# A change to a kernel

A Trainium2 kernel in raw Bass. Each change is traced through the code before it is run; then its result is given, and at the end why.

## The inputs

From the reference program:

~~~python
kernel_name = 'mk_xattn_seq_d1_seqx_r2_9a43aa'
~~~

The reference program's inputs, by name, type and shape:

~~~text
x: float32 [8, 512, 1024]
ctx_2048: float32 [8, 512, 1024]
mask_Bx1xSxS2_ff0: float32 [8, 1, 512, 512]
L0_xattn_Wq: float32 [1024, 1024]
L0_xattn_bq: float32 [1024]
L0_xattn_Wk: float32 [1024, 256]
L0_xattn_bk: float32 [256]
L0_xattn_Wv: float32 [1024, 256]
L0_xattn_bv: float32 [256]
L0_xattn_Wo: float32 [1024, 1024]
L0_xattn_bo: float32 [1024]
L0_xattn_gamma: float32 [1024]
L0_xattn_beta: float32 [1024]
~~~

## The kernel

This version passes the check below. Parts that the changes do not touch are left out, as marked.

~~~python
from contextlib import ExitStack
import concourse.bass as bass
from concourse import mybir
F32 = mybir.dt.float32
F32R = mybir.dt.float32r
ALU = mybir.AluOpType
ACT = mybir.ActivationFunctionType
P = 128
# ... lines 9 to 14 stand in the diff
        at.append((pos, len(at), entry))
    more = not (last and g == 7)
    mixed = 32 - HEAD - TAIL
    inner = 16 - HEAD - TAIL
    p2_at = list(range(HEAD)) + [HEAD + (mixed * (n + 1)) // (inner + 1) - 1 for n in range(inner)] + \
        list(range(32 - TAIL, 32))
    p1_at = [pos for pos in range(32) if pos not in p2_at]
    for i, x in enumerate(p2_at):
        put(x, "p2", i)
    if more:
        put(-0.5, "load_stack")
# ... lines 26 to 37 stand in the diff
        for j in range(2):
# ... lines 39 to 46 stand in the diff
            put(14.6 + 4 * st, "mask_turn", st)
# ... lines 48 to 55 stand in the diff
            x = first + gap * d
            put(x, "x_turn", src, d)
            if d + 2 < 8:
# ... lines 59 to 110 stand in the diff
    KV = wk.shape[1]
    HD = 32
    NG = KV // HD
    GH = D // KV
    KD = D // P
    LT, ST = L // P, S // P
    SCALE = float(HD) ** -0.5
    EPS = 1e-6
    NB = B
    assert (L, S, GH * HD, NG, KD) == (512, 512, P, 8, 8)
# ... lines 121 to 158 stand in the diff
        def sem(name):
            return stack.enter_context(nc.semaphore(name))
        def dram(name, shape, dt):
            return nc.dram_tensor(name, shape, dt, kind="Internal").ap()
        q_hi_d = dram("q_hi_d", [NB * NG, P, L], F32)
        q_lo_d = dram("q_lo_d", [NB * NG, P, L], F32)
        k_hi_d = dram("k_hi_d", [NB * 2, P, S], F32)
        k_lo_d = dram("k_lo_d", [NB * 2, P, S], F32)
        o_d = dram("o_d", [NB * NG, P, L], F32)
        r_d = dram("r_d", [NB * NG, GH, L], F32)
        ri_d = dram("ri_d", [NB * NG, GH, L], F32)
        w_hi = sb("w_hi", [P, KD, D + 2 * KV], F32R)
        w_lo = sb("w_lo", [P, KD, D + 2 * KV], F32R)
        xT_hi = sb("xT_hi", [P, KD, L], F32R)
        xT_lo = sb("xT_lo", [P, KD, L], F32R)
        x_raw = sb("x_raw", [P, 2, L], F32)
        ident = sb("ident", [P, P], F32)
        ones = sb("ones", [P, HD], F32)
        bq_c = sb("bq_c", [P, NG], F32)
        bq_s = sb("bq_s", [P, NG], F32)
        bkv_c = sb("bkv_c", [P, 4], F32)
        eps_c = sb("eps_c", [P, 1], F32)
        row_max = sb("row_max", [P, 4 * GH], F32)
        shift = sb("shift", [P, 2 * 4 * GH], F32R)
        shift_rows = sb("shift_rows", [2 * 4 * GH, P], F32R)
        vT_sb = sb("vT_sb", [P, 2, S], F32)
# ... lines 185 to 187 left out
        with ExitStack() as first_part:
            def sb1(name, shape, dt):
                return sb(name, shape, dt, first_part)
            mask_l = sb1("mask_l", [P, LT, S], F32)
            mask_s = sb1("mask_s", [P, ST, L], F32)
            probs = sb1("probs", [P, 8, L], F32)
            q_stack = [sb1(f"q_stack{i}", [98, GH, L], F32R) for i in range(2)]
            k_stack = [sb1(f"k_stack{i}", [98, S], F32R) for i in range(2)]
            v_sb = sb1("v_sb", [P, ST, KV], F32)
            part = sb1("part", [P, L], F32)
# ... lines 198 to 205 left out
        bo_b = sb("bo_b", [P, D], F32)
        gamma_b = sb("gamma_b", [P, D], F32)
        beta_b = sb("beta_b", [P, D], F32)
        stats = sb("stats", [P, 2, 6], F32)
        mean_var = sb("mean_var", [P, 2], F32)
# ... lines 211 to 217 stand in the diff
        bias_scaled = sem("bias_scaled")
        w_in = [sem(f"w_in{i}") for i in range(8)]
        w_hi_done, w_lo_done = sem("w_hi_done"), sem("w_lo_done")
# ... lines 221 to 226 stand in the diff
        mask_in = sem("mask_in")
        stack_in = sem("stack_in")
        p1_done, max_done = sem("p1_done"), sem("max_done")
        neg_hi, neg_lo = sem("neg_hi"), sem("neg_lo")
        shift_in = sem("shift_in")
        p2_done, masked, exp_done = sem("p2_done"), sem("masked"), sem("exp_done")
        pv_done = sem("pv_done")
        acc_done, sum_done = sem("acc_done"), sem("sum_done")
        o_out, r_out, out_stored = sem("o_out"), sem("r_out"), sem("out_stored")
        wo_in = [sem("wo_in0"), sem("wo_in1")]
        wo_hi_done, wo_lo_done = sem("wo_hi_done"), sem("wo_lo_done")
        r_in, r_done, ri_stored = sem("r_in"), sem("r_done"), sem("ri_stored")
        rows_in = sem("rows_in")
        o_in = [sem(f"o_in{i}") for i in range(4)]
        normed, on_hi, on_lo = sem("normed"), sem("on_hi"), sem("on_lo")
        res_in = [sem("res_in0"), sem("res_in1")]
        res_bo = sem("res_bo")
        y_full, y_added = sem("y_full"), sem("y_added")
        y_stat, y_mv, y_std, y_rstd, y_cen = (sem(n) for n in ("y_stat", "y_mv", "y_std", "y_rstd", "y_cen"))
        z_done = sem("z_done")
        z_stored = [sem("z_stored0"), sem("z_stored1")]
# ... lines 248 to 252 left out
        def wait(eng, s, value):
            if not (isinstance(value, int) and value <= 0):
                eng.wait_ge(s, value)
# ... lines 256 to 259 left out
        def walk(eng, do):
# ... lines 261 to 265 left out
            with eng.Fori(1, NB - 1) as t:
                for g in range(NG):
                    for e in STEPS[g]:
                        do(t, g, e)
            for g in range(NG):
                for e in LAST[g]:
                    do(NB - 1, g, e)
        def group(t, g):
            return NG * t + g
        def first(t, g):
# ... lines 276 to 295 stand in the diff
            cut = NG * (NB - 1)
            r = (a[0:cut] if part == 0 else a[cut:NG * NB]).rearrange("g h l -> (g h l)")
            return r.rearrange("(p f) -> p f", p=P)
        def halves(odd):
            if odd:
                return w_hi[:, :, D:D + 512], w_lo[:, :, D:D + 512]
            return xT_hi[:, :, :], xT_lo[:, :, :]
        block = stack.enter_context(nc.Block())
        @block.sync
        def _(sp):
            def w_piece(n):
                if n < 16:
# ... lines 308 to 330 stand in the diff
                elif kind == "load_mask":
                    wait(sp, max_done, 128 * (t + 1))
                    sp.dma_start(mask_l[:, :, :], mask[t + 1, 0].rearrange("(a p) s -> p a s", p=P))\
                      .then_inc(mask_in, 16)
                elif kind == "split" and e[1] not in (2, 3) and not made_before(t, e):
                    m, nt = e[1], t - e[2]
                    sp.wait_ge(part_lo_done, split_no(nt, m))
                    hi_dst, lo_dst = (k_hi_d, k_lo_d) if m < 2 else (q_hi_d, q_lo_d)
                    row = 2 * (nt + 1) + m if m < 2 else NG * (nt + 1) + m - 4
                    sp.dma_start(hi_dst[row], part_hi[:, :].bitcast(F32)).then_inc(qk_stored, 16)
                    sp.dma_start(lo_dst[row], part[:, :]).then_inc(qk_stored, 16)
                elif kind == "load_stack":
                    G = group(t, g) + 1
                    b = (g + 1) % 2
                    nt, ng = (t, g + 1) if g + 1 < NG else (t + 1, 0)
                    counts = 16 * (G - 1), 32 * split_no(nt - 1, 4 + ng)
                    counted_ahead(sp, *counts)
                    wait(sp, p2_done, counts[0])
                    wait(sp, qk_stored, counts[1])
                    q_hi, q_lo = (a[G].rearrange("(h d) l -> d h l", h=GH) for a in (q_hi_d, q_lo_d))
                    kr = 2 * nt + ng // 4
                    k0 = HD * (ng % 4)
                    k_hi, k_lo = (a[kr][k0:k0 + HD, :] for a in (k_hi_d, k_lo_d))
                    for i, (q, k) in enumerate(((q_hi, k_hi), (q_lo, k_hi), (q_hi, k_lo))):
                        sp.dma_start(k_stack[b][HD * i:HD * (i + 1), :].bitcast(F32), k).then_inc(stack_in, 16)
                        sp.dma_start(q_stack[b][HD * i:HD * (i + 1), :, :].bitcast(F32), q).then_inc(stack_in, 16)
# ... lines 357 to 363 stand in the diff
                elif kind == "out_before" and not first(t, g):
                    store_o(group(t, g) - 1)
                elif kind == "sums_out_before" and not first(t, g):
                    store_r(group(t, g) - 1)
                elif kind == "wo_hi_lo":
# ... lines 369 to 371 left out
                    sp.dma_start(x_raw[:, n % 2, :], wo[(n // 2) * P:(n // 2 + 1) * P,
                                                        (n % 2) * 512:(n % 2 + 1) * 512]).then_inc(wo_in[n % 2], 16)
                elif kind == "recip":
                    sp.wait_ge(out_stored, 32 * NG * (NB - 1))
# ... lines 376 to 378 left out
            def store_o(G):
                sp.wait_ge(o_out, G + 1)
                sp.dma_start(o_d[G], out_sb[:, :]).then_inc(out_stored, 16)
            def store_r(G):
                sp.wait_ge(r_out, G + 1)
                sp.dma_start(r_d[G], out_sb[0:P:HD, :]).then_inc(out_stored, 16)
# ... lines 385 to 387 left out
            sp.wait_ge(out_stored, 32 * NG * NB)
# ... lines 389 to 392 left out
            def load_o(b, g):
                n = NG * b + g
                wait(sp, on_lo, n - 3)
# ... lines 396 to 399 left out
            def load_res(b, lt):
                T = LT * b + lt
                wait(sp, y_added, 2 * (T - 1))
# ... lines 403 to 436 left out
            sp.wait_ge(z_stored[0], 16 * 2 * NB)
            sp.wait_ge(z_stored[1], 16 * 2 * NB)
        @block.gpsimd
        def _(pool):
            nc.gpsimd.memset(ident[:, :], 0.0).then_inc(consts_ready, 1)
            nc.gpsimd.memset(ones[:, :], 1.0).then_inc(consts_ready, 1)
            nc.gpsimd.memset(eps_c[:, :], EPS).then_inc(consts_ready, 1)
            for i in range(2):
                pool.wait_ge(consts_ready, 3 + i)
                nc.gpsimd.memset(k_stack[i][96:98, :].bitcast(F32), 1.0).then_inc(consts_ready, 1)
# ... lines 447 to 449 left out
            def do(t, g, e):
                kind = e[0]
                if kind == "split" and e[1] not in (2, 3) and not made_before(t, e):
                    pool.wait_ge(part_hi_done, split_no(t - e[2], e[1]))
                    nc.gpsimd.tensor_tensor(part[:, :], part[:, :], part_hi[:, :].bitcast(F32), ALU.subtract)\
                      .then_inc(part_lo_done, 1)
                elif kind == "p2" and e[1] >= 4:
                    i = e[1]
                    G = group(t, g)
                    st, h = i // 4, i % 4
                    if st == 1 and h == 0:
                        wait(pool, sum_done, G)
                    if st >= 2:
                        pool.wait_ge(acc_done, 12 * G + 4 * (st - 2) + h + 1)
                    pool.wait_ge(exp_done, 16 * G + i + 1)
                    nc.gpsimd.tensor_tensor(acc[:, h, :], probs[:, h, :] if st == 1 else acc[:, h, :],
                                            probs[:, 4 * (st % 2) + h, :], ALU.add).then_inc(acc_done, 1)
                elif kind == "wo_hi_lo":
                    n = e[1]
                    pool.wait_ge(wo_hi_done, n + 1)
                    k, c = n // 2, (n % 2) * 512
                    nc.gpsimd.tensor_tensor(w_lo[:, k, c:c + 512], x_raw[:, n % 2, :],
                                            w_hi[:, k, c:c + 512].bitcast(F32), ALU.subtract).then_inc(wo_lo_done, 1)
            walk(pool, do)
            def lo(b, g, odd):
                n = NG * b + g
                _, d_lo = halves(odd)
                d_hi, _ = halves(odd)
                pool.wait_ge(on_hi, n + 1)
                nc.gpsimd.tensor_tensor(d_lo[:, g, :], o_raw[:, g % 4, :], d_hi[:, g, :].bitcast(F32),
                                        ALU.subtract).then_inc(on_lo, 1)
# ... lines 481 to 488 left out
            def batch_rows(b, odd, more):
                for lt in range(LT):
# ... lines 491 to 493 left out
                        lo(b + 1, 2 * lt + 1, 1 - odd)
            with pool.Fori(0, NB // 2 - 1) as p:
                batch_rows(2 * p, 0, True)
                batch_rows(2 * p + 1, 1, True)
            batch_rows(NB - 2, 0, True)
# ... lines 499 to 552 stand in the diff
                    act.wait_ge(masked, n + 1)
# ... lines 554 to 560 stand in the diff
                    out_r(group(t, g) - 1)
                elif kind == "wo_hi_lo":
# ... lines 563 to 569 stand in the diff
                wait(act, out_stored, 32 * G)
                nc.scalar.activation(out_sb[:, :], O_ps[:, :], ACT.Copy).then_inc(o_out, 1)
            def out_r(G):
                act.wait_ge(sum_done, G + 1)
                act.wait_ge(out_stored, 32 * G + 16)
                nc.scalar.activation(out_sb[:, :], R_ps[:, :], ACT.Copy).then_inc(r_out, 1)
            walk(act, do)
            out_o(NB * NG - 1)
            out_r(NB * NG - 1)
            def hi(b, g, odd):
                n = NG * b + g
                d_hi, _ = halves(odd)
                act.wait_ge(normed, n + 1)
                wait(act, y_full, 8 * (b - 1) if not (isinstance(b, int) and b == 0) else 0)
                nc.scalar.activation(d_hi[:, g, :], o_raw[:, g % 4, :], ACT.Copy).then_inc(on_hi, 1)
            def root(b, lt):
                T = LT * b + lt
                act.wait_ge(y_mv, T + 1)
                nc.scalar.activation(std[:, :], mean_var[:, 1:2], ACT.Sqrt, bias=eps_c[:, :]).then_inc(y_std, 1)
# ... lines 589 to 597 left out
            batch_rows(1, 1, True)
            with act.Fori(1, NB // 2 - 1) as p:
                batch_rows(2 * p, 0, True)
                batch_rows(2 * p + 1, 1, True)
            batch_rows(NB - 2, 0, True)
# ... lines 603 to 621 stand in the diff
                    h, lt = i // 4, i % 4
                    if i == 0:
                        dve.wait_ge(mask_in, 16 * (t + 2) if g == 7 else 16 * (t + 1))
# ... lines 625 to 631 stand in the diff
                    G = group(t, g) + 1
# ... lines 633 to 639 stand in the diff
                                                   in1=shift[:, 0:16].bitcast(F32), op0=ALU.mult, op1=ALU.subtract)\
                      .then_inc(neg_lo, 1)
                elif kind == "p2":
                    i = e[1]
# ... lines 644 to 652 stand in the diff
                    nc.vector.reciprocal(sums[:, 0:EARLY], sums[:, 0:EARLY]).then_inc(r_done, 1)
            walk(dve, do)
            dve.wait_ge(r_in, 32)
            nc.vector.reciprocal(sums[:, EARLY:], sums[:, EARLY:]).then_inc(r_done, 1)
            def norm(b, g):
# ... lines 658 to 663 left out
            def rows(b, lt):
# ... lines 665 to 667 left out
                for c in range(2):
                    dve.wait_ge(y_full, 2 * T + c + 1)
                    nc.vector.tensor_tensor(y_sb[:, i, c * 512:(c + 1) * 512], Y[2 * i + c][:, :],
                                            x_res[:, i, c * 512:(c + 1) * 512], ALU.add).then_inc(y_added, 1)
# ... lines 672 to 678 left out
                wait(dve, z_stored[i], 16 * (2 * b + lt // 2))
                nc.vector.scalar_tensor_tensor(out=z_sb[:, i, :], in0=y_sb[:, i, :], scalar=mean_var[:, 0:1],
                                               in1=gamma_b[:, :], op0=ALU.subtract, op1=ALU.mult).then_inc(y_cen, 1)
# ... lines 682 to 685 left out
                nc.vector.scalar_tensor_tensor(out=z_sb[:, i, :], in0=z_sb[:, i, :], scalar=rstd[:, :],
                                               in1=beta_b[:, :], op0=ALU.mult, op1=ALU.add).then_inc(z_done, 1)
# ... lines 688 to 694 left out
            with dve.Fori(1, NB - 1) as b:
                batch_rows(b, True)
            batch_rows(NB - 1, False)
        @block.tensor
        def _(pe):
            pe.wait_ge(consts_ready, 6)
            def do(t, g, e):
# ... lines 702 to 807 stand in the diff
                pe.wait_ge(on_lo, NG * (b + 1))
                for lt in range(LT):
                    T = LT * b + lt
                    i = lt % 2
                    for c in range(2):
                        if isinstance(b, int) and b == 0 and lt < 2:
                            pe.wait_ge(exp_done, 16 * NG * NB)
                            pe.wait_ge(max_done, 16 * NG * NB)
                        else:
                            pe.wait_ge(y_added, 2 * (T - 2) + c + 1)
                        for k in range(KD):
                            for n, (o, w) in enumerate(((d_hi, w_lo), (d_lo, w_hi), (d_hi, w_hi))):
                                mm = nc.tensor.matmul(Y[2 * i + c][:, :], o[:, k, lt * P:(lt + 1) * P],
                                                      w[:, k, c * 512:(c + 1) * 512],
                                                      start=(k == 0 and n == 0), stop=(k == KD - 1 and n == 2))
                        mm.then_inc(y_full, 1)
# ... lines 824 to 830 left out
def kernel(**inputs):
# ... lines 832 to 837 left out
    for name in _INS:
        a = _np.ascontiguousarray(inputs[name])
        arrays[f"in_{name}_dram"] = a
        args.append(nc.dram_tensor(f"in_{name}_dram", a.shape, _mybir.dt.from_np(a.dtype), kind="ExternalInput").ap())
    shape = inputs["x"].shape
    args.append(nc.dram_tensor("out_0_dram", shape, _mybir.dt.float32, kind="ExternalOutput").ap())
# ... lines 844 to 846 left out
~~~

## The check

Each version is built for the chip and then run in the instruction-level simulator with its race detector on. The run must end, and the outputs must be finite and agree with the reference within bounds. A version can fail by a data race, a semaphore race, a deadlock, NaN or inf, wrong values, a read of memory that it has not written, or a refusal by the build. The simulator fills memory that was never written with NaN and refuses most reads of bytes that still belong to an earlier tile.

## Change 1, to the kernel above

~~~diff
--- before.py
+++ after.py
@@ -9,6 +9,15 @@
 LOWEST = -3.4028234e38
 HEAD, TAIL = 5, 7
 FILL = 8
+PROJECT = {1: range(24, 60), 2: range(60, 96), 4: range(120, 162), 5: range(162, 204),
+           6: range(204, 246), 7: range(246, 288)}
+def places(count):
+    return [2.2 + 29.3 * n / (count - FILL) for n in range(count - FILL)] + [31.8] * FILL
+def finished(g):
+    if g in PROJECT:
+        at = places(len(PROJECT[g]))
+        return [(n // 24, at[n - PROJECT[g][0]]) for n in PROJECT[g] if n % 24 == 23]
+    return []
 def timeline(g, project, last):
     at = []
     def put(pos, *entry):
@@ -26,12 +35,12 @@
         for i, x in enumerate(p1_at):
             put(x, "p1", i)
         put(p1_at[-1] + 0.4, "shift_neg")
-        put(p2_at[-TAIL] + 0.6, "shift_turn")
-        put(p2_at[-TAIL + 1] + 0.6, "shift_out")
+        put(p2_at[-TAIL] + SHIFT[0], "shift_turn")
+        put(p2_at[-TAIL] + SHIFT[1], "shift_out")
     put(p2_at[1] + 0.1, "pv_before")
     put(p2_at[2] + 0.1, "out_before")
     put(p2_at[3] + 0.1, "sums_before")
-    put(p2_at[7] + 0.1, "sums_out_before")
+    put(p2_at[3] + 3.1, "sums_out_before")
     for st in range(3):
         put(p2_at[4 * st + 5] + 0.1, "pv", st)
     if g == 0:
@@ -39,8 +48,8 @@
             put(1.3 + j, "v_turn", j)
             put(2.2 + j, "v_out", j)
         for st in (2, 3):
-            put(6.6 + 2 * (st - 2), "mask_turn", st)
-            put(7.6 + 2 * (st - 2), "mask_out", st)
+            put(p2_at[3] + 3.6 + 2 * (st - 2), "mask_turn", st)
+            put(p2_at[3] + 4.5 + 2 * (st - 2), "mask_out", st)
     if g == 7 and more:
         put(-0.7, "load_mask")
         for st in (0, 1):
@@ -48,8 +57,8 @@
             put(16.6 + 4 * st, "mask_out", st)
     if project and g in (0, 3):
         src = g // 3
-        first = 11.0 if g == 0 else 3.0
-        gap = (31.0 - first - 1) / 8
+        first = 4.0 if g == 0 else 2.0
+        gap = (31.0 - first - 2) / 8
         for d in range(2):
             put(-0.4, "x_load", src, d)
         for d in range(8):
@@ -59,52 +68,72 @@
                 put(x + 0.01, "x_load", src, d + 2)
             put(x + 1.0, "x_hi", src, d)
             put(x + 1.5, "x_lo", src, d)
-    if project and g in (1, 2, 4, 5, 6, 7):
-        m = 2 * (g - 1) if g < 3 else 4 + 2 * (g - 4)
-        where = []
-        for pos in range(2, 32):
-            alone = pos < HEAD or pos >= 32 - TAIL
-            where += [pos + 0.5] * (2 if alone else 1)
-        where += [31.8] * FILL
-        where = sorted(where + where[HEAD:48])[:48] if len(where) < 48 else where[:24] + where[-24:]
-        for n in range(0, 48, 2):
-            put(where[n], "mm", m + n // 24, n % 24, n % 24 + 2)
-        put(where[23] + 0.7, "keep", m, 0)
-        put(where[23] + 1.4, "split", m, 0)
-    if g in (2, 3, 5, 6, 7, 0) and (project or g == 0):
-        m = {2: 1, 3: 3, 5: 5, 6: 7, 7: 9, 0: 11}[g]
-        back = 1 if g == 0 else 0
-        put(0.6, "keep", m, back)
-        put(1.2, "split", m, back)
+            put(min(x + 3.6, 31.8), "mm", 4 * src, 3 * d, 3 * d + 3)
+    if project and g in PROJECT:
+        where, steps = places(len(PROJECT[g])), PROJECT[g]
+        for n in range(0, len(steps), 2):
+            put(where[n], "mm", steps[n] // 24, steps[n] % 24, steps[n] % 24 + 2)
+    for m, x in ([(4 * (g // 3), 31.8)] if g in (0, 3) else finished(g)):
+        if project and x < 30:
+            put(x + 0.7, "keep", m, 0)
+            put(x + 1.4, "split", m, 0)
+    pg = (g - 1) % 8
+    for m, x in ([(4 * (pg // 3), 31.8)] if pg in (0, 3) else finished(pg)):
+        if (project or g == 0) and x >= 30:
+            put(0.6, "keep", m, 1 if g == 0 else 0)
+            put(1.2, "split", m, 1 if g == 0 else 0)
     if last and g in (1, 2, 3, 4):
         for n in range(4):
             put(4.5 + 7 * n, "wo_hi_lo", 4 * (g - 1) + n)
     if last and g == 5:
         put(3.5, "recip", 0)
-    return [e for _, _, e in sorted(at, key=lambda x: (x[0], x[1]))]
+    return with_banks([e for _, _, e in sorted(at, key=lambda x: (x[0], x[1]))])
+SHIFT = (0.6, 1.6)
+def with_banks(entries):
+    got, seen = [], []
+    for e in entries:
+        if e[0] in ("p1", "p2"):
+            n = len(seen)
+            got.append((e[0], e[1], n % 4, seen[n - 4] if n >= 4 else None))
+            seen.append((e[0], e[1]))
+        else:
+            got.append(e)
+    return got
 def prologue():
-    at = []
+    at = [("x_load", 0, 0), ("x_load", 0, 1)] + [("w_load", k) for k in range(8)]
+    at.append(("biases",))
     for src in range(2):
-        at += [("x_load", src, 0), ("x_load", src, 1)]
+        if src == 1:
+            at += [("x_load", src, 0), ("x_load", src, 1)]
         for d in range(8):
+            if src == 0:
+                at += [("w_split", d), ("w_load", d + 8)]
             at.append(("x_turn", src, d))
             if d + 2 < 8:
                 at.append(("x_load", src, d + 2))
             at += [("x_hi", src, d), ("x_lo", src, d)]
+            if d > 0:
+                at.append(("mm", 4 * src, 3 * d - 3, 3 * d))
+        at.append(("mm", 4 * src, 21, 24))
         if src == 0:
             at.append(("load_mask",))
-        for m in (range(4) if src == 0 else range(4, 12)):
+            for k in range(8, 24):
+                at.append(("w_split", k))
+                if k + 8 < 24:
+                    at.append(("w_load", k + 8))
+        at += [("keep", 4 * src, 0), ("split", 4 * src, 0)]
+        if src == 1:
+            at.append(("load_stack",))
+        for m in (range(1, 4) if src == 0 else range(5, 12)):
             at.append(("mm", m, 0, 24))
             at += [("keep", m, 0), ("split", m, 0)]
-            if m == 4:
-                at.append(("load_stack",))
             if m in (5, 6):
                 at += [("mask_turn", m - 5), ("mask_out", m - 5)]
-            if m >= 7:
-                at += [("p1", i) for i in range(4 * (m - 7), min(4 * (m - 6), 16))]
-            if m == 10:
+            if m >= 6:
+                at += [("p1", i) for i in range(4 * (m - 6), min(4 * (m - 5), 16))]
+            if m == 9:
                 at += [("shift_neg",), ("shift_turn",), ("shift_out",)]
-    return at
+    return with_banks(at)
 def attention_kernel(nc, x, ctx, mask, wq, bq, wk, bk, wv, bv, wo, bo, gamma, beta, out):
     B, L, D = x.shape
     S = ctx.shape[1]
@@ -121,38 +150,24 @@
     STEPS = [timeline(g, True, False) for g in range(NG)]
     LAST = [timeline(g, False, True) for g in range(NG)]
     FIRST = prologue()
-    def uses(entries, bank):
-        got = []
-        for e in entries:
-            if e[0] == "x_turn" and e[2] % 2 == bank:
-                got.append(e)
-            if bank == 0 and e[0] == "mm" and e[2] == 0:
-                got.append(("mm", e[1]))
-            if bank == 1 and e[0] in ("v_turn", "mask_turn"):
-                got.append(e)
-        return got
-    def spare1(steps):
+    def uses(steps, c):
         got = []
         for g, step in enumerate(steps):
             for e in step:
-                if e[0] == "shift_turn":
-                    got.append(("shift_turn", g))
-                else:
-                    got += uses([e], 1)
+                if c < 2 and e[0] == "mm" and e[2] == 0 and e[1] % 2 == c:
+                    got.append(("mm", e[1]))
+                elif c == 1 and e[0] in ("x_turn", "v_turn") or c == 2 and e[0] == "mask_turn":
+                    got.append(e)
+                elif c == 2 and e[0] == "shift_turn":
+                    got.append((e[0], g if len(steps) > 1 else NG - 1))
         return got
-    BODY0 = [u for step in STEPS for u in uses(step, 0)]
-    FIRST0 = uses(FIRST, 0)
-    BODY1, LAST1 = spare1(STEPS), spare1(LAST)
-    FIRST1 = [("shift_turn", NG - 1) if e[0] == "shift_turn" else e
-              for e in FIRST if e[0] == "shift_turn" or uses([e], 1)]
-    assert len(BODY0) == len(FIRST0) == 20
-    def use0(t, key):
-        return FIRST0.index(key) + 1 if isinstance(t, int) and t < 0 else 20 * (t + 1) + BODY0.index(key) + 1
-    def use1(t, key):
+    FIRST_USES = [uses([FIRST], c) for c in range(3)]
+    BODY_USES = [uses(STEPS, c) for c in range(3)]
+    def use(t, c, key):
         if isinstance(t, int) and t < 0:
-            return FIRST1.index(key) + 1
-        order = LAST1 if isinstance(t, int) and t == NB - 1 else BODY1
-        return len(FIRST1) + len(BODY1) * t + order.index(key) + 1
+            return FIRST_USES[c].index(key) + 1
+        order = uses(LAST, c) if isinstance(t, int) and t == NB - 1 else BODY_USES[c]
+        return len(FIRST_USES[c]) + len(BODY_USES[c]) * t + order.index(key) + 1
     with ExitStack() as stack:
         def sb(name, shape, dt, where=stack):
             return where.enter_context(nc.sbuf_tensor(name, shape, dt))
@@ -211,7 +226,7 @@
         std = sb("std", [P, 1], F32)
         rstd = sb("rstd", [P, 1], F32)
         bank = [stack.enter_context(nc.psum_tensor(f"bank{i}", [P, 512], F32)) for i in range(8)]
-        S1, S2, O_ps, R_ps, C = bank[0:2], bank[2:4], bank[4], bank[5], bank[6:8]
+        S, O_ps, R_ps, C = bank[0:4], bank[4], bank[5], bank[6:8]
         Y = bank[0:4]
         consts_ready = sem("consts_ready")
         biases_in = sem("biases_in")
@@ -221,6 +236,7 @@
         x_in = [sem("x_in0"), sem("x_in1")]
         c_full = [sem("c_full0"), sem("c_full1")]
         c_free = [sem("c_free0"), sem("c_free1")]
+        turn_done, turn_out = sem("turn_done"), sem("turn_out")
         x_hi_done = sem("x_hi_done")
         part_hi_done, part_lo_done = sem("part_hi_done"), sem("part_lo_done")
         qk_stored = sem("qk_stored")
@@ -276,20 +292,17 @@
             return isinstance(t, int) and t == 0 and g == 0
         def made_before(t, e):
             return isinstance(t, int) and t == 0 and e[2] == 1
-        def use_c(t, c, key):
-            return use0(t, key) if c == 0 else use1(t, key)
         def use_of_turn(t, src, d):
             if d >= 2:
-                return use_c(t, d % 2, ("x_turn", src, d - 2))
+                return use(t, 1, ("x_turn", src, d - 2))
             if src == 1:
-                return use_c(t, d % 2, ("x_turn", 0, d + 6))
+                return use(t, 1, ("x_turn", 0, d + 6))
             if isinstance(t, int) and t < 0:
                 return 0
-            return use_c(t - 1, d % 2, ("x_turn", 1, d + 6))
+            return use(t - 1, 1, ("x_turn", 1, d + 6))
         def mask_use(t, st):
-            if st < 2:
-                return use1(t - 1, ("mask_turn", st))
-            return use1(t, ("mask_turn", st))
+            return use(t - 1 if st < 2 else t, 2, ("mask_turn", st))
+        W_ORDER = list(range(16, 24)) + list(range(16))
         def w_place(n):
             return (n // 2, (n % 2) * 512) if n < 16 else (n - 16, D)
         def rows_of(a, part):
@@ -308,23 +321,22 @@
                     return [(slice(0, 512), wq[(n // 2) * P:(n // 2 + 1) * P, (n % 2) * 512:(n % 2 + 1) * 512])]
                 k = n - 16
                 return [(slice(0, KV), wk[k * P:(k + 1) * P, :]), (slice(KV, 2 * KV), wv[k * P:(k + 1) * P, :])]
-            order = list(range(16, 24)) + list(range(16))
-            for k, n in enumerate(order):
-                if k >= 8:
-                    sp.wait_ge(w_lo_done, k - 7)
-                for cols, src in w_piece(n):
-                    sp.dma_start(probs[:, k % 8, cols], src).then_inc(w_in[k % 8], 16)
-                if k == 0:
+            def do(t, g, e):
+                kind = e[0]
+                if kind == "w_load":
+                    k = e[1]
+                    wait(sp, w_lo_done, k - 7)
+                    for cols, src in w_piece(W_ORDER[k]):
+                        sp.dma_start(probs[:, k % 8, cols], src).then_inc(w_in[k % 8], 16)
+                elif kind == "biases":
                     with nc.allow_non_contiguous_dma(reason="bias columns, once"):
                         sp.dma_start(bq_c[:, :], bq.rearrange("(g p) -> p g", p=P)).then_inc(biases_in, 16)
                         sp.dma_start(bkv_c[:, 0:2], bk.rearrange("(g p) -> p g", p=P)).then_inc(biases_in, 16)
                         sp.dma_start(bkv_c[:, 2:4], bv.rearrange("(g p) -> p g", p=P)).then_inc(biases_in, 16)
-            def do(t, g, e):
-                kind = e[0]
-                if kind == "x_load":
+                elif kind == "x_load":
                     src, d = e[1], e[2]
                     before = use_of_turn(t, src, d)
-                    wait(sp, c_full[d % 2], before)
+                    wait(sp, c_full[1], before)
                     dram_in = (ctx, x)[src][t + 1].rearrange("(a p) d -> p a d", p=P)[:, :, d * P:(d + 1) * P]
                     sp.dma_start(x_raw[:, d % 2, :].rearrange("p (a d) -> p a d", a=LT), dram_in)\
                       .then_inc(x_in[d % 2], 16)
@@ -357,7 +369,7 @@
                 elif kind == "shift_out":
                     G = group(t, g) + 1
                     b = (g + 1) % 2
-                    wait(sp, c_free[1], use1(t, ("shift_turn", g)))
+                    wait(sp, turn_out, use(t, 2, ("shift_turn", g)))
                     for r in range(2):
                         sp.dma_start(q_stack[b][96 + r:97 + r, :, :].bitcast(F32),
                                      shift_rows[16 * r:16 * (r + 1), :].bitcast(F32)).then_inc(shift_in, 16)
@@ -499,54 +511,55 @@
             batch_rows(NB - 1, 1, False)
         @block.scalar
         def _(act):
-            order = list(range(16, 24)) + list(range(16))
-            count = [0] * 8
-            for k, n in enumerate(order):
-                count[k % 8] += 32 if n >= 16 else 16
-                act.wait_ge(w_in[k % 8], count[k % 8])
-                d, c = w_place(n)
-                nc.scalar.activation(w_hi[:, d, c:c + 512], probs[:, k % 8, :], ACT.Copy).then_inc(w_hi_done, 1)
-            act.wait_ge(biases_in, 48)
-            nc.scalar.mul(bq_s[:, :], bq_c[:, :], SCALE).then_inc(bias_scaled, 1)
-            act.wait_ge(bias_scaled, 1)
             def do(t, g, e):
                 kind = e[0]
-                if kind == "x_hi":
+                if kind == "w_split":
+                    k = e[1]
+                    n = W_ORDER[k]
+                    act.wait_ge(w_in[k % 8], 32 + 16 * (k // 8))
+                    d, c = w_place(n)
+                    nc.scalar.activation(w_hi[:, d, c:c + 512], probs[:, k % 8, :], ACT.Copy).then_inc(w_hi_done, 1)
+                elif kind == "biases":
+                    act.wait_ge(biases_in, 48)
+                    nc.scalar.mul(bq_s[:, :], bq_c[:, :], SCALE).then_inc(bias_scaled, 1)
+                    act.wait_ge(bias_scaled, 1)
+                elif kind == "x_hi":
                     src, d = e[1], e[2]
-                    act.wait_ge(c_full[d % 2], use_c(t, d % 2, ("x_turn", src, d)))
-                    nc.scalar.activation(xT_hi[:, d, :], C[d % 2][:, :], ACT.Copy).then_inc(x_hi_done, 1)
+                    act.wait_ge(c_full[1], use(t, 1, ("x_turn", src, d)))
+                    nc.scalar.activation(xT_hi[:, d, :], C[1][:, :], ACT.Copy).then_inc(x_hi_done, 1)
                 elif kind == "keep" and not made_before(t, e):
                     m, nt = e[1], t - e[2]
-                    act.wait_ge(c_full[0], use0(nt, ("mm", m)))
+                    c = m % 2
+                    act.wait_ge(c_full[c], use(nt, c, ("mm", m)))
                     if m in (2, 3):
-                        nc.scalar.activation(vT_sb[:, m - 2, :], C[0][:, :], ACT.Identity, bias=bkv_c[:, m:m + 1])\
-                          .then_inc(c_free[0], 1)
+                        nc.scalar.activation(vT_sb[:, m - 2, :], C[c][:, :], ACT.Identity, bias=bkv_c[:, m:m + 1])\
+                          .then_inc(c_free[c], 1)
                     else:
                         wait(act, qk_stored, 32 * (split_no(nt, m) - 1))
                         scale, bias = (1.0, bkv_c[:, m:m + 1]) if m < 2 else (SCALE, bq_s[:, m - 4:m - 3])
-                        nc.scalar.activation(part[:, :], C[0][:, :], ACT.Identity, scale=scale, bias=bias)\
-                          .then_inc(c_free[0], 1)
+                        nc.scalar.activation(part[:, :], C[c][:, :], ACT.Identity, scale=scale, bias=bias)\
+                          .then_inc(c_free[c], 1)
                 elif kind == "split" and e[1] not in (2, 3) and not made_before(t, e):
-                    act.wait_ge(c_free[0], use0(t - e[2], ("mm", e[1])))
+                    act.wait_ge(c_free[e[1] % 2], use(t - e[2], e[1] % 2, ("mm", e[1])))
                     nc.scalar.activation(part_hi[:, :], part[:, :], ACT.Copy).then_inc(part_hi_done, 1)
                 elif kind == "v_out":
                     j = e[1]
-                    act.wait_ge(c_full[1], use1(t, ("v_turn", j)))
+                    act.wait_ge(c_full[1], use(t, 1, ("v_turn", j)))
                     wait(act, pv_done, 4 * NG * t)
                     nc.scalar.activation(v_sb[:, :, j * P:(j + 1) * P],
                                          C[1][:, :].rearrange("p (s d) -> p s d", s=ST), ACT.Copy)\
                       .then_inc(c_free[1], 1)
                 elif kind == "mask_out":
                     st = e[1]
-                    act.wait_ge(c_full[1], use1(t, ("mask_turn", st)))
+                    act.wait_ge(turn_done, use(t, 2, ("mask_turn", st)))
                     nt = t + 1 if g == 7 else t
                     wait(act, masked, 128 * nt - 16 + 4 * st + 4 if not (isinstance(nt, int) and nt == 0) else 0)
-                    nc.scalar.activation(mask_s[:, st, :], C[1][:, :], ACT.Copy).then_inc(c_free[1], 1)
+                    nc.scalar.activation(mask_s[:, st, :], R_ps[:, :], ACT.Copy).then_inc(turn_out, 1)
                 elif kind == "shift_out":
                     G = group(t, g) + 1
-                    act.wait_ge(c_full[1], use1(t, ("shift_turn", g)))
+                    act.wait_ge(turn_done, use(t, 2, ("shift_turn", g)))
                     wait(act, shift_in, 32 * G)
-                    nc.scalar.activation(shift_rows[:, :], C[1][0:32, 0:P], ACT.Copy).then_inc(c_free[1], 1)
+                    nc.scalar.activation(shift_rows[:, :], R_ps[0:32, 0:P], ACT.Copy).then_inc(turn_out, 1)
                 elif kind == "p2":
                     i = e[1]
                     n = 16 * group(t, g) + i
@@ -554,7 +567,7 @@
                     wait(act, pv_done, 4 * group(t, g) + i // 4 - 1)
                     st, h = i // 4, i % 4
                     wait(act, acc_done, 12 * group(t, g) + (h - 7, h - 3, h + 1, h + 1)[st])
-                    nc.scalar.activation(probs[:, i % 8, :], S2[i % 2][:, :], ACT.Exp).then_inc(exp_done, 1)
+                    nc.scalar.activation(probs[:, i % 8, :], S[e[2]][:, :], ACT.Exp).then_inc(exp_done, 1)
                 elif kind == "out_before" and not first(t, g):
                     out_o(group(t, g) - 1)
                 elif kind == "sums_out_before" and not first(t, g):
@@ -563,7 +576,7 @@
                     n = e[1]
                     act.wait_ge(wo_in[n % 2], 16 * (n // 2 + 1))
                     k, c = n // 2, (n % 2) * 512
-                    act.wait_ge(c_full[0], 20 * NB)
+                    act.wait_ge(c_full[1], use(NB - 2, 1, ("mm", 11)))
                     nc.scalar.activation(w_hi[:, k, c:c + 512], x_raw[:, n % 2, :], ACT.Copy).then_inc(wo_hi_done, 1)
             def out_o(G):
                 act.wait_ge(pv_done, 4 * (G + 1))
@@ -603,19 +616,19 @@
             batch_rows(NB - 1, 1, False)
         @block.vector
         def _(dve):
-            order = list(range(16, 24)) + list(range(16))
-            for k, n in enumerate(order):
-                dve.wait_ge(w_hi_done, k + 1)
-                d, c = w_place(n)
-                nc.vector.tensor_tensor(w_lo[:, d, c:c + 512], probs[:, k % 8, :],
-                                        w_hi[:, d, c:c + 512].bitcast(F32), ALU.subtract).then_inc(w_lo_done, 1)
             def do(t, g, e):
                 kind = e[0]
-                if kind == "x_lo":
+                if kind == "w_split":
+                    k = e[1]
+                    dve.wait_ge(w_hi_done, k + 1)
+                    d, c = w_place(W_ORDER[k])
+                    nc.vector.tensor_tensor(w_lo[:, d, c:c + 512], probs[:, k % 8, :],
+                                            w_hi[:, d, c:c + 512].bitcast(F32), ALU.subtract).then_inc(w_lo_done, 1)
+                elif kind == "x_lo":
                     src, d = e[1], e[2]
                     dve.wait_ge(x_hi_done, x_hi_no(t, src, d))
-                    nc.vector.tensor_tensor(xT_lo[:, d, :], C[d % 2][:, :], xT_hi[:, d, :].bitcast(F32),
-                                            ALU.subtract).then_inc(c_free[d % 2], 1)
+                    nc.vector.tensor_tensor(xT_lo[:, d, :], C[1][:, :], xT_hi[:, d, :].bitcast(F32),
+                                            ALU.subtract).then_inc(c_free[1], 1)
                 elif kind == "p1":
                     i = e[1]
                     n = 16 * (group(t, g) + 1) + i
@@ -625,7 +638,7 @@
                     counted_ahead(dve, n + 1)
                     dve.wait_ge(w_hi_done, 24)
                     dve.wait_ge(p1_done, n + 1)
-                    nc.vector.tensor_tensor_reduce(out=S1[i % 2][:, :], in0=S1[i % 2][:, :], in1=mask_l[:, lt, :],
+                    nc.vector.tensor_tensor_reduce(out=S[e[2]][:, :], in0=S[e[2]][:, :], in1=mask_l[:, lt, :],
                                                    scale=1.0, scalar=LOWEST, op0=ALU.add, op1=ALU.max,
                                                    accum_out=row_max[:, i:i + 1]).then_inc(max_done, 1)
                 elif kind == "shift_neg":
@@ -633,7 +646,7 @@
                     dve.wait_ge(max_done, 16 * (G + 1))
                     if not (isinstance(t, int) and t < 0):
                         pt, pg = (t, g - 1) if g > 0 else (t - 1, NG - 1)
-                        dve.wait_ge(c_full[1], use1(pt, ("shift_turn", pg)))
+                        dve.wait_ge(turn_done, use(pt, 2, ("shift_turn", pg)))
                     nc.vector.tensor_scalar(shift[:, 0:16], row_max[:, :], -1.0, None, ALU.mult).then_inc(neg_hi, 1)
                     dve.wait_ge(neg_hi, G + 1)
                     nc.vector.scalar_tensor_tensor(out=shift[:, 16:32], in0=row_max[:, :], scalar=-1.0,
@@ -644,9 +657,9 @@
                     st = i // 4
                     n = 16 * group(t, g) + i
                     if g == 0 and i % 4 == 0:
-                        dve.wait_ge(c_free[1], mask_use(t, st))
+                        dve.wait_ge(turn_out, mask_use(t, st))
                     dve.wait_ge(p2_done, n + 1)
-                    nc.vector.tensor_tensor(S2[i % 2][:, :], S2[i % 2][:, :], mask_s[:, st, :], ALU.add)\
+                    nc.vector.tensor_tensor(S[e[2]][:, :], S[e[2]][:, :], mask_s[:, st, :], ALU.add)\
                       .then_inc(masked, 1)
                 elif kind == "recip":
                     dve.wait_ge(r_in, 16)
@@ -702,106 +715,114 @@
                 kind = e[0]
                 if kind == "x_turn":
                     src, d = e[1], e[2]
-                    c = d % 2
-                    n = use_c(t, c, ("x_turn", src, d))
-                    pe.wait_ge(x_in[c], 16 * (8 * (t + 1) + 4 * src + d // 2 + 1))
-                    wait(pe, c_free[c], n - 1)
+                    n = use(t, 1, e)
+                    pe.wait_ge(x_in[d % 2], 16 * (8 * (t + 1) + 4 * src + d // 2 + 1))
+                    wait(pe, c_free[1], n - 1)
                     for a in range(LT):
-                        mm = nc.tensor.transpose(C[c][:, a * P:(a + 1) * P], x_raw[:, c, a * P:(a + 1) * P],
+                        mm = nc.tensor.transpose(C[1][:, a * P:(a + 1) * P], x_raw[:, d % 2, a * P:(a + 1) * P],
                                                  ident[:, :])
-                    mm.then_inc(c_full[c], 1)
+                    mm.then_inc(c_full[1], 1)
                 elif kind == "mm":
                     m, a, b = e[1], e[2], e[3]
+                    c = m % 2
                     col = D + m * P if m < 4 else (m - 4) * P
                     if a == 0:
-                        if isinstance(t, int) and t == -1 and m == 0:
-                            pe.wait_ge(w_lo_done, 8)
                         if isinstance(t, int) and t == -1 and m == 4:
                             pe.wait_ge(w_lo_done, 24)
-                        wait(pe, c_free[0], use0(t, ("mm", m)) - 1)
-                        if m in (0, 4):
-                            for c in range(2):
-                                pe.wait_ge(c_free[c], use_c(t, c, ("x_turn", m // 4, 6 + c)))
+                        wait(pe, c_free[c], use(t, c, ("mm", m)) - 1)
+                    if m in (0, 4):
+                        if isinstance(t, int) and t == -1 and m == 0:
+                            pe.wait_ge(w_lo_done, a // 3 + 1)
+                        pe.wait_ge(c_free[1], use(t, 1, ("x_turn", m // 4, a // 3)))
                     for n in range(a, b):
                         d, part = n // 3, n % 3
                         w = (w_lo, w_hi, w_hi)[part]
                         xx = (xT_hi, xT_lo, xT_hi)[part]
-                        mm = nc.tensor.matmul(C[0][:, :], w[:, d, col:col + P], xx[:, d, :],
+                        mm = nc.tensor.matmul(C[c][:, :], w[:, d, col:col + P], xx[:, d, :],
                                               start=(n == 0), stop=(n == 23))
                     if b == 24:
-                        mm.then_inc(c_full[0], 1)
+                        mm.then_inc(c_full[c], 1)
                 elif kind == "v_turn":
                     j = e[1]
-                    n = use1(t, e)
+                    n = use(t, 1, e)
                     wait(pe, c_free[1], n - 1)
-                    if j == 0:
-                        pe.wait_ge(c_free[0], use0(t - 1, ("mm", 3)))
+                    pe.wait_ge(c_free[j % 2], use(t - 1, j % 2, ("mm", 2 + j)))
                     for s in range(ST):
                         mm = nc.tensor.transpose(C[1][:, s * P:(s + 1) * P], vT_sb[:, j, s * P:(s + 1) * P],
                                                  ident[:, :])
                     mm.then_inc(c_full[1], 1)
-                elif kind == "mask_turn":
-                    st = e[1]
-                    n = use1(t, e)
-                    wait(pe, c_free[1], n - 1)
-                    if st == 0:
-                        pe.wait_ge(mask_in, 16 * (t + 2))
-                    for a in range(LT):
-                        mm = nc.tensor.transpose(C[1][:, a * P:(a + 1) * P], mask_l[:, a, st * P:(st + 1) * P],
-                                                 ident[:, :])
-                    mm.then_inc(c_full[1], 1)
-                elif kind == "shift_turn":
-                    G = group(t, g) + 1
-                    wait(pe, c_free[1], use1(t, ("shift_turn", g)) - 1)
-                    pe.wait_ge(neg_lo, G + 1)
-                    nc.tensor.transpose(C[1][0:32, 0:P], shift[:, :].bitcast(F32), ident[:, :])\
-                      .then_inc(c_full[1], 1)
+                elif kind in ("mask_turn", "shift_turn"):
+                    n = use(t, 2, e if kind == "mask_turn" else (kind, g))
+                    wait(pe, turn_out, n - 1)
+                    wait(pe, r_out, group(t, g))
+                    if kind == "mask_turn":
+                        st = e[1]
+                        if st == 0:
+                            pe.wait_ge(mask_in, 16 * (t + 2))
+                        for a in range(LT):
+                            mm = nc.tensor.transpose(R_ps[:, a * P:(a + 1) * P],
+                                                     mask_l[:, a, st * P:(st + 1) * P], ident[:, :])
+                    else:
+                        pe.wait_ge(neg_lo, group(t, g) + 2)
+                        mm = nc.tensor.transpose(R_ps[0:32, 0:P], shift[:, :].bitcast(F32), ident[:, :])
+                    mm.then_inc(turn_done, 1)
                 elif kind == "p1":
                     i = e[1]
-                    G = group(t, g) + 1
                     b = (g + 1) % 2
                     h, lt = i // 4, i % 4
                     if i == 0:
-                        pe.wait_ge(stack_in, 96 * (G + 1))
-                    wait(pe, max_done, 16 * G + i - 1)
-                    nc.tensor.matmul(S1[i % 2][:, :], q_stack[b][0:96, h, lt * P:(lt + 1) * P], k_stack[b][0:96, :],
+                        pe.wait_ge(stack_in, 96 * (group(t, g) + 2))
+                    score_bank_free(t, g, e)
+                    nc.tensor.matmul(S[e[2]][:, :], q_stack[b][0:96, h, lt * P:(lt + 1) * P], k_stack[b][0:96, :],
                                      start=True, stop=True).then_inc(p1_done, 1)
                 elif kind == "p2":
                     i = e[1]
-                    G = group(t, g)
                     b = g % 2
                     st, h = i // 4, i % 4
                     if i == 0:
-                        pe.wait_ge(shift_in, 32 * (G + 1))
-                    wait(pe, exp_done, 16 * G + i - 1)
-                    nc.tensor.matmul(S2[i % 2][:, :], k_stack[b][0:98, st * P:(st + 1) * P], q_stack[b][0:98, h, :],
+                        pe.wait_ge(shift_in, 32 * (group(t, g) + 1))
+                    score_bank_free(t, g, e)
+                    nc.tensor.matmul(S[e[2]][:, :], k_stack[b][0:98, st * P:(st + 1) * P], q_stack[b][0:98, h, :],
                                      start=True, stop=True).then_inc(p2_done, 1)
                 elif kind == "pv":
                     pv(t, group(t, g), g, e[1])
                 elif kind == "sums_before" and not first(t, g):
-                    sums_over_keys(group(t, g) - 1)
+                    sums_over_keys(t, group(t, g) - 1, (g - 1) % NG)
                 elif kind == "pv_before" and not first(t, g):
                     pv(t, group(t, g) - 1, (g - 1) % NG, 3)
+            def score_bank_free(t, g, e):
+                G = group(t, g)
+                if e[3] is not None:
+                    if e[3][0] == "p1":
+                        pe.wait_ge(max_done, 16 * (G + 1) + e[3][1] + 1)
+                    else:
+                        pe.wait_ge(exp_done, 16 * G + e[3][1] + 1)
+                elif first(t, g):
+                    pe.wait_ge(max_done, 12 + e[2] + 1)
+                elif not (isinstance(t, int) and t < 0):
+                    pe.wait_ge(exp_done, 16 * G - 4 + e[2] + 1)
             def pv(t, G, g, st):
                 pe.wait_ge(exp_done, 16 * G + 4 * st + 4)
                 if st == 0:
                     wait(pe, o_out, G)
                     if g == 0:
-                        pe.wait_ge(c_free[1], use1(t, ("v_turn", 1)))
+                        pe.wait_ge(c_free[1], use(t, 1, ("v_turn", 1)))
                 for h in range(GH):
                     mm = nc.tensor.matmul(O_ps[HD * h:HD * (h + 1), :], v_sb[:, st, HD * g:HD * (g + 1)],
                                           probs[:, 4 * (st % 2) + h, :], start=(st == 0), stop=(st == ST - 1))
                 mm.then_inc(pv_done, 1)
-            def sums_over_keys(G):
+            def sums_over_keys(t, G, g):
                 pe.wait_ge(acc_done, 12 * (G + 1))
                 wait(pe, r_out, G)
+                if not (isinstance(t, int) and t == NB):
+                    pe.wait_ge(turn_out, use(t if g < NG - 1 else t - 1, 2, ("shift_turn", g)))
                 for h in range(GH):
                     mm = nc.tensor.matmul(R_ps[HD * h:HD * (h + 1), :], ones[:, :], acc[:, h, :],
                                           start=True, stop=True)
                 mm.then_inc(sum_done, 1)
             walk(pe, do)
             pv(NB - 1, NB * NG - 1, NG - 1, 3)
-            sums_over_keys(NB * NG - 1)
+            sums_over_keys(NB, NB * NG - 1, NG - 1)
             pe.wait_ge(wo_lo_done, 16)
             def batch_rows(b, odd):
                 d_hi, d_lo = halves(odd)
~~~

### Trace

1. Hunks in order.
 - Helpers: `PROJECT`, `places`, `finished` spread the projection steps.
 - `timeline`: new positions for sums_out, mask_out and x; `mm` for m=0 and 4 is interleaved with `x_turn`. `with_banks` gives p1/p2 a bank and the previous user.
 - `prologue`: weight loads and splits become entries, and p1 starts one m earlier.
 - `use` replaces `use0`/`use1`, with three counters: C[0], C[1] and R_ps.
 - PSUM: S1 and S2 merge into `S = bank[0:4]`. New semaphores are `turn_done` and `turn_out`.
 - Sync, scalar and vector: `w_load`, `w_split`, `biases`; C[m%2]; mask and shift leave from R_ps.
 - Tensor: x_turn only in C[1], mm in C[m%2], `score_bank_free`, and `sums_over_keys` with a turn wait.

2. Names. `S, O_ps, R_ps, C = ...` rebinds `S`, which was `ctx.shape[1]`. Printed numeric uses (`mask_l`, `k_stack`, `vT_sb`, `k_hi_d`, `ST`) all come before that line, and later printed code uses `ST`. `SHIFT` and `with_banks` are module names, resolved when the kernel calls `timeline`. Some later lines are left out and cannot be checked.

3. Positions. mixed=20 and inner=4 give p2_at = 0,1,2,3,4,8,12,16,20,25..31. p1_at is 5,6,7,9,10,11,13,14,15,17,18,19,21..24, which is 16 entries. In a full group the 32 entries use banks n%4, and the last four are p2 12..15 in banks 0..3.

4. Is a score bank reused early? For e[3]=("p2",i), the wait is `exp_done, 16 * G + i + 1`, the count of that exp. For ("p1",i), it is `max_done, 16 * (G + 1) + i + 1`, and p1 in group G belongs to G+1. At a group start, bank k held p2 12+k of G-1, whose count is 16(G-1)+13+k; the line gives 16G-4+k+1, equal. Group 0 follows prologue p1 12+k, and `max_done, 12 + e[2] + 1` matches. The prologue's first four uses need nothing. The last group has only p2, still n%4. PE, DVE and ACT all index `S[e[2]]` from the same entry.

5. Weight loads. For k=0..7 each slot gets two DMAs, 32; k=8..15 gives 48 and k=16..23 gives 64, which matches `32 + 16 * (k // 8)`. `w_load` k waits w_lo_done k-7, so slot k%8 has been read by DVE, and DVE had waited on ACT's read. SP issues 0..7 and the biases without blocking. Then w_load d+8 waits for w_split d, which is earlier in the list. m=0 at piece d waits `w_lo_done, a // 3 + 1`; W_ORDER starts with 16..23, so its column block d is ready. m=1..3 follow with all eight ready, and m=4 waits 24. Later exps into probs follow `masked`, which DVE raises after its splits.

6. C[1] counts. In the prologue: x_turn(0,0..7), mm 1, mm 3, x_turn(1,0..7), mm 5,7,9,11. In the body: v_turn 0,1 at 1.3 and 2.3, x_turn from 4.0, mm 1 in g=1, mm 3 ending g=2, x_turn in g=3 from 2.0, then mm 5,7,9,11. Can an odd mm be open when a turn strikes C[1]? mm 3 ends at 31.8 of g=2 and is kept at 0.6 of g=3. mm 11 ends in g=7 and is kept at 0.6 of g=0, before v_turn. Each new use waits `c_free[1]` at n-1, so increments from DVE and ACT alternate in a fixed order. No two can satisfy the same wait.

7. C[0] counts: mm 0,2,4,6,8,10. mm 2 runs from g=1 index 24 to g=2 index 11. mm 6 ends at g=5 index 5, mm 8 at g=6 index 11, and mm 10 at g=7 index 17. Each ends before the next even m starts. Steps go in pairs from even bounds, and 24 is even, so no pair crosses an m. The open sum in C[0] is not disturbed by transposes in C[1], since the Trainium skill's PSUM page limits bit clearing to the bank written.

8. Keeps. Finished at x below 30: m=1 (26.3), 2 (13.7), 5 (22.0), 6 (6.5), 7 (27.2), 8 (11.7), 10 (16.9). The others, 0,3,4,9,11, go to 0.6 of the next group. Each m appears once, in rising order, so `split_no` order holds. load_stack in g=6 wants m=11 of the earlier body, split in g=0; g=7 wants m=4, split in g=4. Both precede it. LAST keeps m=11 in g=0 through `or g == 0`.

9. xT reuse. mm 0 piece d waits `use(t, 1, ("x_turn", 0, d))` on c_free[1], raised by x_lo after x_hi, so both halves of slice d are written. x_turn d=0 in the body follows mm 11 on PE, and x_hi waits its c_full. The skill says matmuls complete in program order, so the old xT has been read. mm 3 before the g=3 turns closes the same way. x_raw slots wait the turn two back, or d+6 of the other source.

10. v_turn j reads vT_sb[j] from m=2+j in C[j%2]. The wait on `c_free[j % 2]` at that mm's use is right for j=0 and j=1.

11. R_ps now has sums, masks and shifts. In group g: sums of G-1 at 3.1, out_r at 6.1, masks at 6.6 and 8.6 (g=0) or 14.6 and 18.6 (g=7), shift at 25.6. Does a turn overwrite unread sums? `wait(pe, r_out, group(t, g))` needs G, and out_r(G-1) raises it to G. Do sums overwrite an unread turn? The last turn before them is the shift of group g-1; the wait uses key g-1, with t-1 when that is 7. At g=0 the call passes g=7 and gives t-1. The final call with t=NB has no turn after shift 6, which the g=7 sums waited for. Turns wait turn_out n-1 among themselves. ACT alone reads R_ps, and PE is held off it in every case, so there is no bank collision.

12. Does moving out_r to 6.1 block? It needs sum_done (sums at 3.1, which need acc_done of the previous group) and out_stored after store_o at 2.1. Both are earlier in the list. Mask turns at 6.6 come after it. Pool's i=4 waits sum_done, also already reachable.

13. Masks: mask_out st=1 in g=7 at 20.6 needs masked i=7, at position 16. For g=0, st=2 is out at 7.5 and used by p2 i=8 at 20. DVE waits turn_out with `mask_use`, t-1 for st 0 and 1. Shift: shift_neg at 24.4 follows p1 15 at 24, the turn is at 25.6 and the out at 26.6. SP waits turn_out for this shift before its DMA. The key is NG-1 in the prologue.

14. Tail: wo overwrites w_hi after `c_full[1]` reaches mm 11 of NB-2, the last projection. Pool's w_lo follows it through wo_hi_done. The waits in the left-out wo load lines are not visible; x_raw's last turn lies before SP's passed p2_done waits.

15. Every wait found points at an earlier entry, and the counts match at the first, middle and last batch. The riskiest new access is R_ps shared by sums and turns, closed by `wait(pe, r_out, group(t, g))` and the turn_out wait in `sums_over_keys`. The forecast is a pass; what remains open is the left-out lines.

Verdict before the run: it passes the check (chance of passing: 87 in 100).

### Result

The version passed the check.

## Why change 1 passed

A near version deadlocked:

~~~text
DeadlockException: Deadlock detected!
simulate(): machine quiescent with 10 timeline(s) still parked — deadlock:
  Core 0: PE waits for ACT, ACT waits for DVE, DVE waits for PE.
  The program has branches, so an instruction said to be still to come may never run.
  Core 0: PE is stuck at I-10702 (EventSemaphore, just before kernel.py:763): r_out (Sem139) is 6 and must be >= 7. ACT I-3755 (Activation, kernel.py:588) would add 1, but comes 3 instructions after I-3751, where ACT is stuck; 17 more instructions would add to it.
[cut]
~~~

From that version to this one:

~~~diff
--- before.py
+++ after.py
@@ -41,5 +41,5 @@
     put(p2_at[2] + 0.1, "out_before")
     put(p2_at[3] + 0.1, "sums_before")
-    put(p2_at[7] + 0.1, "sums_out_before")
+    put(p2_at[3] + 3.1, "sums_out_before")
     for st in range(3):
         put(p2_at[4 * st + 5] + 0.1, "pv", st)
@@ -49,6 +49,6 @@
             put(2.2 + j, "v_out", j)
         for st in (2, 3):
-            put(p2_at[7] + 0.6 + (st - 2), "mask_turn", st)
-            put(p2_at[7] + 1.5 + (st - 2), "mask_out", st)
+            put(p2_at[3] + 3.6 + 2 * (st - 2), "mask_turn", st)
+            put(p2_at[3] + 4.5 + 2 * (st - 2), "mask_out", st)
     if g == 7 and more:
         put(-0.7, "load_mask")
~~~

The easiest break is `R_ps`, now shared by key sums and turns. Each turn runs `wait(pe, r_out, group(t, g))`, so ACT's copy of the previous group's sums must precede it without depending on later PE work.

In this version `put(p2_at[3] + 3.1, "sums_out_before")` places that copy at 6.1. The sums are at 3.1. The first turns afterwards are at 6.6 in g=0, 14.6 in g=7, and 25.6 for the shift.

The near version had `put(p2_at[7] + 0.1, "sums_out_before")`, which is 16.1. In g=7 the st=0 `mask_turn` at 14.6 therefore came first. With t=0 it needs `r_out` 7, and the message reports 6. PE cannot issue the p1 entry i=8 at position 15 or the p2 entry i=7 at position 16. DVE walks the same list, so it stops at the p1 entry for `p1_done` and never raises `masked` for the p2 entry. ACT needs that `masked` count before the copy at 16.1, so it never reaches the copy. This is the printed PE, ACT, DVE cycle.

The g=0 masks of the near version, at 16.6 and 17.6, already followed 16.1, so the second hunk does not cure it. The deciding rule comes from the code: engines walk one entry list in order, and a wait must not need an entry placed behind it that its engine reaches only after later work of the waiting engine.

On a chip. No chip run of this version is shown, and a pass in the simulator leaves that open.

The trace in hindsight. The forecast was right. Step 11 decided it, with sums at 3.1, `out_r` at 6.1, and g=7 masks at 14.6 and 18.6; step 12 showed that the copy depends only on earlier entries. Step 12 names only the turns at 6.6, although the near miss is at 14.6, which step 11 lists.

Recounted, p2 positions, bank reuse counts 16G-3+k, load counts 32, 48 and 64, and finish places 26.3, 13.7, 22.0, 6.5, 27.2, 11.7 and 16.9 all hold.

Steps 2 and 14 leave some left-out lines open; the pass settles them for the checked run only.

To carry over. When a PSUM bank gains a second use guarded by a wait on its evacuation, check in every kind of group that the evacuation entry precedes that wait in the shared step list and needs no matmul issued after it.
